# A change to a kernel

A Trainium2 kernel in raw Bass. Each change is traced through the code before it is run; then its result is given, and at the end why.

## The inputs

From the reference program:

~~~python
kernel_name = 'mk_xattn_seq_d4_seqx_r8_b6ff55'
~~~

The reference program's inputs, by name, type and shape:

~~~text
x: float32 [2, 512, 128]
ctx_768: float32 [2, 77, 96]
mask_BxS_bf0: bool [2, 512]
mask_BxS2_bf0: bool [2, 77]
L0_xattn_ln1_w: float32 [128]
L0_xattn_ln1_b: float32 [128]
L0_xattn_qkv_w: float32 [128, 384]
L0_xattn_qkv_b: float32 [384]
L0_xattn_proj_w: float32 [128, 128]
L0_xattn_proj_b: float32 [128]
L0_xattn_ln2_w: float32 [128]
L0_xattn_ln2_b: float32 [128]
L0_xattn_q_w: float32 [128, 128]
L0_xattn_q_b: float32 [128]
L0_xattn_k_w: float32 [96, 128]
L0_xattn_k_b: float32 [128]
L0_xattn_v_w: float32 [96, 128]
L0_xattn_v_b: float32 [128]
L0_xattn_out_w: float32 [128, 128]
L0_xattn_out_b: float32 [128]
L0_xattn_ln3_w: float32 [128]
L0_xattn_ln3_b: float32 [128]
L0_xattn_mlp1_w: float32 [128, 512]
L0_xattn_mlp1_b: float32 [512]
L0_xattn_mlp2_w: float32 [512, 128]
L0_xattn_mlp2_b: float32 [128]
L1_xattn_Wq: float32 [128, 128]
L1_xattn_bq: float32 [128]
L1_xattn_Wk: float32 [96, 128]
L1_xattn_bk: float32 [128]
L1_xattn_Wv: float32 [96, 128]
L1_xattn_bv: float32 [128]
L1_xattn_Wo: float32 [128, 128]
L1_xattn_bo: float32 [128]
L1_xattn_ln_g: float32 [128]
L1_xattn_ln_b: float32 [128]
L1_xattn_W1: float32 [128, 512]
L1_xattn_b1: float32 [512]
L1_xattn_W2: float32 [512, 128]
L1_xattn_b2: float32 [128]
L2_xattn_ln1_g: float32 [128]
L2_xattn_ln1_b: float32 [128]
L2_xattn_ln2_g: float32 [128]
L2_xattn_ln2_b: float32 [128]
L2_xattn_ln3_g: float32 [128]
L2_xattn_ln3_b: float32 [128]
L2_xattn_sa_wq: float32 [128, 1024]
L2_xattn_sa_wk: float32 [128, 1024]
L2_xattn_sa_wv: float32 [128, 1024]
L2_xattn_sa_wo: float32 [1024, 128]
L2_xattn_sa_bo: float32 [128]
L2_xattn_ca_wq: float32 [128, 1024]
L2_xattn_ca_wk: float32 [96, 1024]
L2_xattn_ca_wv: float32 [96, 1024]
L2_xattn_ca_wo: float32 [1024, 128]
L2_xattn_ca_bo: float32 [128]
L2_xattn_ff_w1: float32 [128, 1024]
L2_xattn_ff_b1: float32 [1024]
L2_xattn_ff_w2: float32 [512, 128]
L2_xattn_ff_b2: float32 [128]
L3_xattn_ln1_g: float32 [128]
L3_xattn_ln1_b: float32 [128]
L3_xattn_ln2_g: float32 [128]
L3_xattn_ln2_b: float32 [128]
L3_xattn_ln3_g: float32 [128]
L3_xattn_ln3_b: float32 [128]
L3_xattn_a1_wq: float32 [128, 1024]
L3_xattn_a1_wk: float32 [128, 1024]
L3_xattn_a1_wv: float32 [128, 1024]
L3_xattn_a1_wo: float32 [1024, 128]
L3_xattn_a1_bo: float32 [128]
L3_xattn_a2_wq: float32 [128, 1024]
L3_xattn_a2_wk: float32 [96, 1024]
L3_xattn_a2_wv: float32 [96, 1024]
L3_xattn_a2_wo: float32 [1024, 128]
L3_xattn_a2_bo: float32 [128]
L3_xattn_ff_w1: float32 [128, 1024]
L3_xattn_ff_b1: float32 [1024]
L3_xattn_ff_w2: float32 [512, 128]
L3_xattn_ff_b2: float32 [128]
~~~

## The kernel

This version passes the check below. Parts that the changes do not touch are left out, as marked.

~~~python
from contextlib import ExitStack
import concourse.bass as bass
from concourse import mybir
F32 = mybir.dt.float32
F32R = mybir.dt.float32r
BF16 = mybir.dt.bfloat16
U8 = mybir.dt.uint8
ALU = mybir.AluOpType
ACT = mybir.ActivationFunctionType
AX = mybir.AxisListType
P = 128
B = 2
T = 512
D = 128
N = B * T
TILES = N // P
QT = T // P
S = 77
SP_ = 78
DC = 96
H = 16
HS = 8
HB = 64
F = 512
FT = F // P
QUADS = H // 4
PAIRS = H // 2
ROWS = 32
# ... lines 29 to 38 left out
for _n, _k in (("l0m", FT), ("l1m", FT), ("l2m", 2 * FT), ("l3m", 2 * FT),
               ("l0saq", QUADS), ("l0sak", QUADS), ("l0caq", QUADS), ("l0cak", QUADS),
               ("l1caq", QUADS), ("l1cak", QUADS), ("nselq", 1), ("nselk", 1)):
# ... lines 42 to 47 left out
WTS = {}
_c = 0
LOADS = [("l0sa",), ("l0ca", "l0m"), ("l1ca", "l1m"), ("l2m",), ("l3m",)]
LOAD_AT = []
for _g in LOADS:
# ... lines 53 to 59 stand in the diff
            WTS[_n + "1"] = _c
            _c += F if _n in ("l0m", "l1m") else 2 * F
            WTS[_n + "2"] = _c
            _c += F
LOAD_AT.append(_c)
NWTS = _c
class Item:
# ... lines 67 to 73 left out
    def slot(self):
# ... lines 75 to 77 left out
    def free(self):
        return self._value(self.c // 2 + 1, self.step // 2)
# ... lines 80 to 83 left out
def count(c, n, per):
    a, m, i = n
    return c + per * a if i is None else i * (per * m) + (c + per * a)
class Small:
    def __init__(self, name, causal, ctx, masked, into, base):
        self.name, self.causal, self.ctx, self.masked, self.into = name, causal, ctx, masked, into
        self.kt = 1 if ctx else QT
# ... lines 91 to 112 stand in the diff
                sched[u] += [("M", n + 1, k) for k in range(ms * (u - 1) // last, ms * u // last)]
            sched[last + 1].append(("T", n + 1, 0))
        if n + 2 < QUADS:
            sched[min(last + 2, len(sched) - 1)].append(("Q", n + 2, 0))
            sched[min(last + 3, len(sched) - 1)].append(("K", n + 2, 0))
        return sched
class Big:
    ctx, kt, kw, g, ms = False, QT, P, B * QT, B * QT
    np = 3 + ms + 1
    PREP = [0, 2] + list(range(4, np + 2))
    FIN = [1, 3]
    T = np - 1
    def __init__(self, name, base):
        self.name = name
        self.item0, self.unit0, self.o0 = base["item"], base["unit"], base["o"]
# ... lines 128 to 148 left out
class Cross(Big):
    ctx, kt, kw, g, ms = True, 1, S, B, B
    np = 6
    PREP = [1, 2, 3, 4, 5, 7]
    FIN = [0, 6]
    T = 5
class Norm:
    def __init__(self, name, src, base, split=False):
# ... lines 157 to 172 left out
    base = dict(item=0, unit=0, o=0, qk=0, mrow=0, hi=0, w=0, big_end=None)
# ... lines 174 to 194 left out
def program(nc, x_in, ctx_in, tmask_row, tmask_col, cmask_row, cmask_col, cols_in, rows_in, wts_in, big_in, out):
    sections = plan()
    with ExitStack() as ctx:
        def sb(name, shape, dt=F32):
            return ctx.enter_context(nc.sbuf_tensor(name, shape, dt))
        def sem(name):
            return ctx.enter_context(nc.semaphore(name))
# ... lines 202 to 208 left out
        wts = sb("wts", [P, NWTS])
        ident = sb("ident", [P, P])
# ... lines 211 to 214 left out
        tm8 = sb("tm8", [1, N], U8)
        tc8 = sb("tc8", [P, TILES], U8)
        cm8 = sb("cm8", [1, B * SP_], U8)
# ... lines 218 to 230 stand in the diff
        vb = sb("vb", [P, 2, TILES, 2, HB + 1])
        bigw = sb("bigw", [P, 2, 4, P])
        h_hi, h_lo = q1[:, 0, 0, :], q1[:, 0, 1, :]
        g_hi, g_lo = k1[:, 0, 0, 0:2 * B * SP_], k1[:, 0, 1, 0:2 * B * SP_]
        mrow = q1[0:HB + 1, 1, 0, :]
        kz = sb("kz", [P, 2, B * SP_])
        sel = sb("sel", [HB + 1, 2, SP_], F32R)
# ... lines 238 to 253 stand in the diff
        st = ctx.enter_context(nc.psum_tensor("st", [P, 2, 512], F32))
        oacc = ctx.enter_context(nc.psum_tensor("oacc", [P, 2, 512], F32))
        work = [ctx.enter_context(nc.psum_tensor(f"work{i}", [P, 2, 512], F32)) for i in range(2)]
        x_loaded = sem("x_loaded")
        consts_loaded = sem("consts_loaded")
        wts_loaded = [sem(f"wts_loaded{i}") for i in range(len(LOADS))]
        wqkv_loaded = [sem("wqkv_loaded0"), sem("wqkv_loaded1")]
        wo_loaded = [sem("wo_loaded0"), sem("wo_loaded1")]
        made = sem("made")
        masks_made = sem("masks_made")
        work_full = sem("work_full")
        work_free = [sem("work_free0"), sem("work_free1")]
# ... lines 266 to 272 stand in the diff
        qk_done = sem("qk_done")
        v_done = sem("v_done")
        mrow_done = sem("mrow_done")
        var_done = sem("var_done")
        std_done = sem("std_done")
# ... lines 278 to 284 stand in the diff
        def _(sp):
            sp.dma_start(x_res[:], x_in.rearrange("(t p) d -> p t d", p=P)).then_inc(x_loaded, 16)
            for dst, src in ((cols[:], cols_in), (rows[:], rows_in), (ctxT[:], ctx_in), (tm8[:], tmask_row),
                             (tc8[:], tmask_col), (cm8[:], cmask_row), (cc8[0:S, :], cmask_col)):
                sp.dma_start(dst, src).then_inc(consts_loaded, 16)
# ... lines 290 to 292 left out
            def move_max_rows(s):
                for n in range(QUADS):
                    it = s.items["T", n, 0]
                    sp.wait_ge(work_free[it.slot], it.free())
                    sp.dma_start(qs[ROW_MAX:P:ROWS, n % 2, :].bitcast(F32), mT[:, :].bitcast(F32)).then_inc(mrow_done, 16)
            def load_pairs(s):
                wq, wk, wv, wo = big_in[s.name]
                kr = DC if s.ctx else D
                def load(n, buf, before):
                    at = n[0] * P if n[2] is None else n[2] * (n[1] * P) + n[0] * P
                    if before is not None:
                        sp.wait_ge(work_full, s.prep(before, s.T).full())
                    sp.dma_start(bigw[:, buf, 0, :], wq[bass.ds(at, P), :] if s.ctx else
                                 wq[:, bass.ds(at, P)]).then_inc(wqkv_loaded[buf], 16)
                    sp.dma_start(bigw[0:kr, buf, 1, :], wk[:, bass.ds(at, P)]).then_inc(wqkv_loaded[buf], 16)
# ... lines 308 to 326 left out
            sp.wait_ge(work_free[last.slot], last.free())
# ... lines 328 to 330 left out
        def _(pool):
            pool.memset(ident[:], 0.0).then_inc(made, 1)
            pool.memset(ident_bf[:], 0.0).then_inc(made, 1)
            pool.memset(after_q[:], 0.0).then_inc(made, 1)
            pool.memset(after_k[:], 0.0).then_inc(made, 1)
            pool.memset(mask_sel[:], 0.0).then_inc(made, 1)
            pool.wait_ge(made, 5)
            for m in (ident, ident_bf):
                pool.affine_select(out=m[:], in_=m[:], compare_op=ALU.not_equal, fill=1.0, base=0,
                                   pattern=[[-1, P]], channel_multiplier=1).then_inc(made, 1)
            pool.affine_select(out=after_q[:], in_=after_q[:], compare_op=ALU.is_ge, fill=-BIG, base=0,
                               pattern=[[-1, P]], channel_multiplier=1).then_inc(made, 1)
            pool.affine_select(out=after_k[:], in_=after_k[:], compare_op=ALU.is_ge, fill=-BIG, base=0,
                               pattern=[[1, P]], channel_multiplier=-1).then_inc(made, 1)
            for j in range(4):
                pool.memset(mask_sel[0:1, ROWS * j + ROW_MASK:ROWS * j + ROW_MASK + 1], 1.0).then_inc(made, 1)
            pool.memset(q1[:].bitcast(F32), 0.0).then_inc(made, 1)
# ... lines 348 to 356 stand in the diff
            pool.memset(sel[HB:HB + 1, 1, :].bitcast(F32), 1.0).then_inc(made, 1)
# ... lines 358 to 364 stand in the diff
        def _(pe):
            def open_item(it):
                if not it.first():
                    pe.wait_ge(work_free[it.slot], it.vacant())
                return work[it.slot]
            def taken(it):
                pe.wait_ge(work_free[it.slot], it.free())
            def norm(s):
                for k in range(2):
# ... lines 374 to 384 left out
                    mm.then_inc(work_full, 1)
# ... lines 386 to 391 left out
            def transpose_out(it):
                w = open_item(it)
                for t in range(TILES):
                    mm = pe.transpose(w[:, t // QT, (t % QT) * P:(t % QT + 1) * P], on[:, t, :], ident[:])
                mm.then_inc(work_full, 1)
            def project_out(it, before, wo):
                w = open_item(it)
                if before.slot != it.slot:
                    taken(before)
                for t in range(TILES):
                    mm = pe.matmul(w[:, t // QT, (t % QT) * P:(t % QT + 1) * P], onT[:, t * P:(t + 1) * P],
                                   wo, start=True, stop=True)
                mm.then_inc(work_full, 1)
# ... lines 405 to 414 left out
            def small(s):
                kr = DC if s.ctx else D
                wv = wts[0:kr, WTS[s.name + "v"]:WTS[s.name + "v"] + D]
                def prepare(item):
                    what, n, k = item
# ... lines 420 to 423 left out
                    elif what == "K":
                        w = open_item(it)
                        wk = wts[0:kr, WTS[s.name + "k"] + n * P:WTS[s.name + "k"] + (n + 1) * P]
# ... lines 427 to 433 left out
                    elif what == "M":
# ... lines 435 to 438 left out
                        if s.ctx:
                            for i in range(2):
                                q0 = b * T + (2 * part + i) * P
                                mm = pe.matmul(w[:, i, 0:4 * SP_], qs[:, buf, q0:q0 + P],
                                               ks[buf][:, :, b * SP_:(b + 1) * SP_], start=True, stop=True)
                        else:
                            keys, q0 = (qt + 1) * P, b * T + qt * P
                            for hh in range(2):
                                pe.matmul(w[:, hh, 0:keys], qs[:, buf, q0:q0 + P],
                                          ks[buf][:, 2 * part + hh, b * T:b * T + keys], start=True, stop=False,
# ... lines 449 to 454 stand in the diff
                        w = open_item(it)
                        for t in range(TILES):
# ... lines 457 to 463 stand in the diff
                    if g:
                        pe.wait_ge(exp_done, g)
                    q0 = kt * P if s.causal else 0
                    kc = (b * T + kt * P) if not s.ctx else b * SP_
                    for hh in range(2):
                        mm = pe.matmul(st[0:s.kw, hh, q0:T], ks[buf][:, 2 * hp + hh, kc:kc + s.kw],
                                       qs[:, buf, b * T + q0:(b + 1) * T], start=True, stop=not s.causal,
                                       skip_group_check=True)
                        if s.causal:
# ... lines 473 to 521 stand in the diff
                        mm = pe.matmul(oacc[:, h, t * (HB + 1):(t + 1) * (HB + 1)],
                                       prob[0:s.kw, slot, h, t * P:(t + 1) * P],
                                       vb[0:s.kw, buf, (b * QT + kt) if not s.ctx else b, h, :],
                                       start=(kt == 0 and t == 0), stop=(kt == s.kt - 1), skip_group_check=True)
                if kt == s.kt - 1:
# ... lines 527 to 533 stand in the diff
                    project_out(s.fin(n, 1), s.fin(n, 0), bigw[:, buf, 3, :])
            def max_rows(s, n):
                taken(s.prep(n, s.T - 1))
                taken(s.prep(n, s.T - 2))
# ... lines 538 to 540 left out
                mm.then_inc(work_full, 1)
            def big(s):
                def prepare(n, buf, k):
                    wq, wk, wv = bigw[:, buf, 0, :], bigw[:, buf, 1, :], bigw[:, buf, 2, :]
                    it = s.prep(n, k)
                    if k == s.T:
                        max_rows(s, n)
                        return
                    if k == 0:
                        pe.wait_ge(wqkv_loaded[buf], s.loaded(n, 48))
                    if k == 2:
                        values(it, wv, False)
                        return
                    w = open_item(it)
                    if k < 2:
                        mm = both_halves(w, wq if k == 0 else wk, hT)
                    else:
                        if k == 3:
                            taken(s.prep(n, 1))
                            if s.prep(n, 0).slot != s.prep(n, 1).slot:
                                taken(s.prep(n, 0))
                        b, t = divmod(k - 3, QT)
                        q0 = b * T + t * P
                        for h in range(2):
                            mm = pe.matmul(w[:, h, :], q1[:, buf, h, q0:q0 + P],
                                           k1[:, buf, h, b * T:(b + 1) * T], start=True, stop=True)
                    mm.then_inc(work_full, 1)
                def scores(n, buf, g):
                    b, kt = divmod(g, s.kt)
                    if g == 0:
                        taken(s.prep(n, s.T))
                    pe.wait_ge(exp_done, count(s.unit0 + g, n, s.g))
# ... lines 573 to 578 left out
                    mm.then_inc(st_full, 1)
                def body(n, buf, first, last):
                    nxt, prev, other = shift(n, 1), shift(n, -1), 1 - buf
                    with_unit = [[0, "A"], [], [1], ["O"], [2, 3], [4, 5], [6, 7, 8], [9, 10]]
                    for g in range(s.g):
# ... lines 584 to 586 left out
                        for k in with_unit[g]:
# ... lines 588 to 590 left out
                            elif not last:
                                prepare(nxt, other, k)
                    weigh(s, n, buf, s.g - 2)
# ... lines 594 to 600 stand in the diff
                finish(s, (PAIRS - 1, 0, None), 1, 0)
                finish(s, (PAIRS - 1, 0, None), 1, 1)
            def cross(s):
                def prepare(n, buf, k):
                    it = s.prep(n, k)
                    if k == 0:
                        pe.wait_ge(wqkv_loaded[buf], s.loaded(n, 48))
                        w = open_item(it)
                        mm = pe.matmul(w[:, 0, 0:B * SP_], bigw[0:DC, buf, 1, :], ctxT[:], start=True, stop=True)
                    elif k == 1:
                        values(it, bigw[0:DC, buf, 2, :], True)
                        return
                    elif k == 2:
                        taken(s.prep(n, 0))
                        w = open_item(it)
                        mm = pe.matmul(w[:, 0, 0:2 * B * SP_], bigw[:, buf, 0, :], kz[:].rearrange("p h c -> p (h c)"),
                                       start=True, stop=True)
                    elif k < s.T:
                        b = k - 3
                        w = open_item(it)
                        if b == 0:
                            taken(s.prep(n, 2))
                        for t in range(QT):
                            q0 = b * T + t * P
                            mm = pe.matmul(w[:, t // 2, (t % 2) * 2 * SP_:(t % 2 + 1) * 2 * SP_], h_hi[:, q0:q0 + P],
                                           g_hi.rearrange("p (h b c) -> p b h c", h=2, b=B)[:, b], start=True, stop=True)
                    else:
                        max_rows(s, n)
                        return
                    mm.then_inc(work_full, 1)
# ... lines 631 to 710 left out
        def _(act):
            def filled(it):
                act.wait_ge(work_full, it.full())
                return work[it.slot]
            def norm(s):
# ... lines 716 to 718 left out
                for k in range(2):
# ... lines 720 to 722 left out
                    if s.name:
                        g, b = COLS[s.name + "g"], COLS[s.name + "b"]
                        ins = act.activation(dst, w[:, 0, :], ACT.Identity, bias=cols[:, b:b + 1], scale=cols[:, g:g + 1])
                        if s.split:
                            ins = act.activation(h_hi[:, k * T:(k + 1) * T], w[:, 0, :], ACT.Identity,
                                                 bias=cols[:, b:b + 1], scale=cols[:, g:g + 1])
                    else:
                        ins = act.activation(dst, w[:, 0, :], ACT.Copy)
                    ins.then_inc(work_free[it.slot], 1)
            def take_out(it):
                w = filled(it)
                act.activation(onT[:], w[:, :, :], ACT.Copy).then_inc(work_free[it.slot], 1)
            def small(s):
                def prepare(item):
                    what, n, _ = item
                    it = s.items[item]
                    if what in "QK":
                        k = "QK".index(what)
                        j = s.qk0 + 2 * n + k
                        w = filled(it)
                        if j >= 2:
                            act.wait_ge(qk_done, j - 1)
                        c = COLS[s.name + what.lower()] + n
                        if k == 1 and s.ctx:
                            dst, src = full[:, j % 2, 0:B * SP_], w[:, 0, 0:B * SP_]
                        else:
                            dst, src = full[:, j % 2, :], w[:, :, :]
                        act.activation(dst, src, ACT.Identity, bias=cols[:, c:c + 1])
                        rounded = half[:, j % 2, 0:dst.shape[-1]].bitcast(F32R)
                        act.activation(rounded, src, ACT.Identity, bias=cols[:, c:c + 1]).then_inc(work_free[it.slot], 1)
                    elif what == "T":
                        w = filled(it)
# ... lines 755 to 772 stand in the diff
                               scale=HB ** -0.5).then_inc(exp_done, 1)
            def big(s):
                def prepare(n, buf, k):
                    it = s.prep(n, k)
                    w = filled(it)
                    if k < 2:
                        dst = q2 if k == 0 else k1
                        act.activation(dst[0:HB, buf, 0, :], w[0:HB, :, :], ACT.Copy).then_inc(hi_done, 1)
                        act.activation(dst[HB:P, buf, 1, :], w[HB:P, :, :], ACT.Copy).then_inc(hi_done, 1)
                    elif k == 2:
                        act.activation(vb[:, buf, :, :, 0:HB], w[:, :, :].rearrange("p b (t h d) -> p (b t) h d", h=2, d=HB),
                                       ACT.Copy).then_inc(work_free[it.slot], 1)
# ... lines 785 to 791 stand in the diff
                    nxt, prev, other = shift(n, 1), shift(n, -1), 1 - buf
                    with_unit = {0: 0, 2: 1, 4: 2}
                    for g in range(s.g):
# ... lines 795 to 803 left out
            def cross(s):
                def prepare(n, buf, k):
                    it = s.prep(n, k)
                    w = filled(it)
                    if k == 0:
                        act.activation(kz[0:HB, 0, :], w[0:HB, 0, 0:B * SP_], ACT.Copy)
                        act.activation(kz[HB:P, 1, :], w[HB:P, 0, 0:B * SP_], ACT.Copy).then_inc(work_free[it.slot], 1)
                    elif k == 1:
                        act.activation(vb[0:S, buf, 0:B, :, 0:HB], w[0:S, :, 0:D].rearrange("p b (h d) -> p b h d", h=2),
                                       ACT.Copy).then_inc(work_free[it.slot], 1)
                    elif k == 2:
                        act.activation(g_hi, w[:, 0, 0:2 * B * SP_], ACT.Copy).then_inc(hi_done, 2)
                    else:
                        act.activation(mrow, w[0:HB + 1, :, :], ACT.Copy).then_inc(work_free[it.slot], 1)
# ... lines 818 to 861 left out
        def _(dve):
            steps = [0]
            def link(ins):
                steps[0] += 1
                ins.then_inc(vec, 1)
                dve.wait_ge(vec, steps[0])
            def filled(it):
                dve.wait_ge(work_full, it.full())
                return work[it.slot]
            def row(name, k=TILES):
                return rows[:, ROWV[name], :].unsqueeze(1).to_broadcast([P, k, D])
            def tiles(ap):
                return ap.rearrange("p b (t d) -> p (b t) d", d=D)
            def norm(s, add):
                if s.name:
                    src = x_res if s.src == "x" else att
                    for t in range(TILES):
                        ins = dve.bn_stats(stats[:, t, :], src[:, t, :])
                    link(ins)
                    for t in range(TILES):
                        ins = dve.bn_aggr(mv[:, t, :], stats[:, t, :])
                    ins.then_inc(var_done, 1)
                    dve.wait_ge(std_done, norm_no[s.name] + 1)
                    link(dve.reciprocal(rstd[:], std[:]))
                    for t in range(TILES):
                        ins = dve.tensor_scalar(z[:, t, :], src[:, t, :], mv[:, t, 0:1], rstd[:, t:t + 1],
                                                ALU.subtract, ALU.mult)
                        if t % QT == QT - 1:
                            ins.then_inc(z_done, 1)
# ... lines 891 to 893 left out
            def add_out(it, into, name=None):
                w = filled(it)
                if into == "x":
                    ins = dve.tensor_tensor(x_res[:], x_res[:], tiles(w[:, :, :]), ALU.add)
                else:
                    ins = dve.tensor_tensor(att[:], tiles(w[:, :, :]), row(name), ALU.add)
                ins.then_inc(work_free[it.slot], 1)
                dve.wait_ge(work_free[it.slot], it.free())
            def small(s):
                it = s.items["V", 0, 0]
                w = filled(it)
# ... lines 905 to 918 stand in the diff
                        w_ = N if k == 0 or not s.ctx else B * SP_
                        c = COLS["nselq" if k == 0 else "nselk"]
                        it = s.items["QK"[k], n, 0]
                        dve.wait_ge(work_free[it.slot], it.free())
                        for h in range(4 if k else 1):
                            r = slice(h * ROWS, (h + 1) * ROWS) if k else slice(0, P)
                            dst = ks[n % 2][r, h, 0:w_] if k else qs[:, n % 2, :]
                            ins = dve.scalar_tensor_tensor(dst, half[r, j % 2, 0:w_], cols[r, c:c + 1],
                                                           full[r, j % 2, 0:w_], ALU.mult, ALU.add)
                        ins.then_inc(qk_done, 1)
                def largest(n, k):
# ... lines 930 to 932 left out
                    if s.ctx:
                        src = w[:, :, 0:4 * SP_].rearrange("p t (h c) -> p t h c", c=SP_)[..., 0:S]
                        dst = mneg[:, b * QT + 2 * part:b * QT + 2 * part + 2, 0:4]
                    else:
# ... lines 937 to 947 stand in the diff
                for n in range(QUADS):
                    if n + 1 < QUADS:
                        split(n + 1)
                    for u, items in enumerate(s.with_units(n)):
# ... lines 952 to 960 stand in the diff
                o = oacc[:, :, 0:QT * (HB + 1)].rearrange("p h (t c) -> p h t c", t=QT)
                r = recip[:].rearrange("p a t h -> p (a t h)")[:, 0:2 * QT].rearrange("p (h t) -> p h t", h=2)
                dve.reciprocal(r, o[:, :, :, HB]).then_inc(vec, 1)
                dve.wait_ge(vec, count(steps0 + b + 1, n, 2))
# ... lines 965 to 971 stand in the diff
                dve.tensor_tensor(x_res[:], x_res[:], tiles(w[:, :, :]), ALU.add).then_inc(work_free[it.slot], 1)
                dve.wait_ge(work_free[it.slot], it.free())
            def big(s):
                steps0 = steps[0]
                def prepare(n, buf, k):
                    it = s.prep(n, k)
                    if k < 2:
                        dve.wait_ge(hi_done, count(2 * (s.hi0 + k + 1), n, 4))
                        w = work[it.slot]
                        for h, r in ((0, slice(0, HB)), (1, slice(HB, P))):
                            other = slice(HB, P) if h == 0 else slice(0, HB)
                            if k == 0:
                                hi, lo = q2[r, buf, h, :], q1[other, buf, h, :]
                            else:
                                hi, lo = k1[r, buf, h, :], k2[r, buf, h, :]
                            dve.tensor_tensor(lo.rearrange("p (b c) -> p b c", b=2), w[r, :, :],
                                              hi.rearrange("p (b c) -> p b c", b=2).bitcast(F32), ALU.subtract)
                            ins = dve.tensor_copy(q1[r, buf, h, :] if k == 0 else k1[other, buf, h, :], hi)
                        ins.then_inc(work_free[it.slot], 1)
                    else:
                        w = filled(it)
# ... lines 993 to 999 stand in the diff
                    nxt, prev, other = shift(n, 1), shift(n, -1), 1 - buf
                    if not last:
                        prepare(nxt, other, 0)
# ... lines 1003 to 1013 left out
            def cross(s):
                steps0 = steps[0]
                before = Item(s.item0 - 1)
                dve.wait_ge(work_free[before.slot], before.free())
                dve.tensor_tensor(h_lo, hT[:], h_hi.bitcast(F32), ALU.subtract).then_inc(h_split, 1)
                def prepare(n, k):
                    it = s.prep(n, k)
                    if k == 2:
                        dve.wait_ge(hi_done, count(2 * (s.hi0 + 1), n, 2))
                        w = work[it.slot]
                        dve.tensor_tensor(g_lo, w[:, 0, 0:2 * B * SP_], g_hi.bitcast(F32),
                                          ALU.subtract).then_inc(work_free[it.slot], 1)
                    else:
                        w = filled(it)
                        b = k - 3
                        src = w[:, :, 0:4 * SP_].rearrange("p a (t h c) -> p a t h c", t=2, h=2)[..., 0:S]
                        dst = mneg[:, b * QT:(b + 1) * QT, 0:HB + 1:HB].rearrange("p (a t) h -> p a t h", a=2)
                        dve.tensor_reduce(dst, src, AX.X, ALU.max, negate=True).then_inc(work_free[it.slot], 1)
# ... lines 1032 to 1047 left out
            def mlp(s):
                if s.gated:
                    for f in range(FT):
                        it, g = s.up(f), s.gate(f)
                        w = filled(it)
                        dve.wait_ge(work_free[g.slot], g.free())
                        c = COLS[s.name] + f
                        dve.scalar_tensor_tensor(actT[:, f, :].rearrange("p (b c) -> p b c", b=2), w[:, :, :], cols[:, c:c + 1],
                                                 gbuf[:, f % 2, :].rearrange("p (b c) -> p b c", b=2), ALU.add,
                                                 ALU.mult).then_inc(work_free[it.slot], 1)
                add_out(s.out(), "x")
            norm_no = {s.name: i for i, s in enumerate([s for s in sections if isinstance(s, Norm) and s.name])}
            z_count, _ = counts(sections)
# ... lines 1061 to 1070 stand in the diff
            adds = {"l0n1": ["l0sao"], "l0n2": ["l0cao"], "l0n3": ["l0b2"], "l1n": ["att", "l1b2"],
                    "l2n1": ["l2sao"], "l2n2": ["l2cao"], "l2n3": ["l2b2"],
                    "l3n1": ["l3sao"], "l3n2": ["l3cao"], "l3n3": ["l3b2"], None: []}
            for s in sections:
# ... lines 1075 to 1084 left out
def counts(sections):
    z_count, v_count, z, v = {}, {}, 0, 0
    for s in sections:
        if isinstance(s, Norm) and s.name:
# ... lines 1089 to 1095 stand in the diff
    import numpy as np
    import concourse.bacc as bacc
    from concourse import mybir as mb
    from concourse.bass_utils import run_bass_kernel_spmd as run
# ... lines 1100 to 1109 left out
        v = f[src].reshape(-1, P).T
        cols[:, COLS[name]:COLS[name] + v.shape[1]] = v
    def blocks(w):
        out = np.zeros(w.shape[:-1] + (H, ROWS), np.float32)
# ... lines 1114 to 1123 stand in the diff
        cols[:, COLS[name]:COLS[name] + QUADS] = v.reshape(QUADS, P).T
    l0 = "L0_xattn_"
    l1 = "L1_xattn_"
    qkv_w, qkv_b = f[l0 + "qkv_w"], f[l0 + "qkv_b"]
# ... lines 1128 to 1134 left out
    wts = np.zeros((P, NWTS), np.float32)
    for name, (wq, wk, wv, wo, bq, bk, bv, bo) in small.items():
        bias_cols(name + "q", bq, ROW_MASK)
# ... lines 1138 to 1144 stand in the diff
                      ("l2b2", "L2_xattn_ff_b2"), ("l3b2", "L3_xattn_ff_b2")):
        rows[:, ROWV[name]] = f[src]
    for name, w1, w2 in (("l0m", l0 + "mlp1_w", l0 + "mlp2_w"), ("l1m", l1 + "W1", l1 + "W2"),
# ... lines 1148 to 1184 left out
~~~

## The check

Each version is built for the chip and then run in the instruction-level simulator with its race detector on. The run must end, and the outputs must be finite and agree with the reference within bounds. A version can fail by a data race, a semaphore race, a deadlock, NaN or inf, wrong values, a read of memory that it has not written, or a refusal by the build. The simulator fills memory that was never written with NaN and refuses most reads of bytes that still belong to an earlier tile.

## Change 1, to the kernel above

~~~diff
--- before.py
+++ after.py
@@ -53,7 +53,7 @@
     LOAD_AT.append(_c)
     for _n in _g:
         if _n.endswith("a"):
-            for _p, _k in (("q", QUADS * P), ("k", QUADS * P), ("v", D), ("o", QUADS * D)):
+            for _p, _k in (("q", QUADS * P), ("k", QUADS * P), ("v", D), ("o", D)):
                 WTS[_n + _p] = _c
                 _c += _k
         else:
@@ -91,22 +91,24 @@
         self.kw = S if ctx else P
         self.m_list = ([(b, tp, None) for b in range(B) for tp in range(2)] if ctx else
                        [(b, hp, qt) for b in range(B) for hp in range(2) for qt in range(QT)])
-        self.units = [(b, hp, kt) for b in range(B) for hp in range(2) for kt in range(self.kt)]
+        self.units = [(b, kt, hp) for b in range(B) for kt in range(self.kt) for hp in range(2)]
         self.first = [("V", 0, 0), ("Q", 0, 0), ("K", 0, 0)] + [("M", 0, k) for k in range(len(self.m_list))] \
             + [("T", 0, 0), ("Q", 1, 0), ("K", 1, 0)]
         order = list(self.first)
         for n in range(QUADS):
             order += sum(self.with_units(n), [])
-        order += [("O", 0, 0)]
+        order += [("N", QUADS - 1, 0), ("A", 0, 0), ("O", 0, 0)]
         self.items = {k: Item(base["item"] + i) for i, k in enumerate(order)}
         self.unit0, self.o0, self.qk0, self.mrow0 = base["unit"], base["o"], base["qk"], base["mrow"]
         base["item"] += len(order)
         base["unit"] += QUADS * len(self.units)
-        base["o"] += QUADS * 4
+        base["o"] += QUADS * 2
         base["qk"] += QUADS * 2
         base["mrow"] += QUADS
     def with_units(self, n):
         sched = [[] for _ in self.units]
+        if n:
+            sched[1].append(("N", n - 1, 0))
         if n + 1 < QUADS:
             ms, last = len(self.m_list), 2 if self.ctx else 11
             for u in range(1, last + 1):
@@ -218,13 +220,15 @@
         cc8 = sb("cc8", [P, B], U8)
         tmask = sb("tmask", [1, N], BF16)
         cmask = sb("cmask", [1, B * SP_], BF16)
+        tkeep = sb("tkeep", [P, TILES])
+        ckeep = sb("ckeep", [P, B])
         stats = sb("stats", [P, TILES, 6])
         mv = sb("mv", [P, TILES, 2])
         std = sb("std", [P, TILES])
         rstd = sb("rstd", [P, TILES])
         q1 = sb("q1", [P, 2, 2, N], F32R)
         k1 = sb("k1", [P, 2, 2, N], F32R)
-        with nc.sbuf_tensor("vs", [P, TILES, H, ROWS], F32) as vs, nc.sbuf_tensor("os_", [P, QUADS, N], F32) as os_:
+        with nc.sbuf_tensor("vs", [P, TILES, H, ROWS], F32) as vs:
             pass
         q2 = sb("q2", [P, 2, 2, N], F32R)
         k2 = sb("k2", [P, 2, 2, N], F32R)
@@ -238,16 +242,16 @@
         full = sb("full", [P, 2, N])
         qs = sb("qs", [P, 2, N], F32R)
         ks = [q1[:].rearrange("p a h n -> p (a h) n"), k1[:].rearrange("p a h n -> p (a h) n")]
-        keep_t = sb("keep_t", [P, TILES, ROWS])
-        keep_c = sb("keep_c", [P, B, ROWS])
-        keep_1 = sb("keep_1", [P, B, ROWS])
         mT = sb("mT", [4, N], F32R)
         mneg = sb("mneg", [P, TILES, HB + 2])
         prob = sb("prob", [P, 2, 2, T])
+        vb_flat = vb[:].rearrange("p a t h c -> p (a t h c)")
+        probs = [prob[:, 0], prob[:, 1]] + [vb_flat[:, i * 2 * T:(i + 1) * 2 * T].rearrange("p (h q) -> p h q", h=2)
+                                            for i in range(2)]
+        recip4 = sb("recip4", [P, TILES, 4])
         recip = sb("recip", [P, 2, QT, 2])
         on = z
         onT = sb("onT", [P, N])
-        rden = onT[:].rearrange("p (b c) -> p b c", b=2)
         gbuf = full
         actT = sb("actT", [P, FT, N])
         half = actT
@@ -266,7 +270,7 @@
         st_full = sem("st_full")
         exp_done = sem("exp_done")
         o_full = sem("o_full")
-        o_normed = sem("o_normed")
+        o_taken = sem("o_taken")
         hi_done = sem("hi_done")
         big_ready = sem("big_ready")
         h_split = sem("h_split")
@@ -278,7 +282,7 @@
         z_done = sem("z_done")
         vec = sem("vec")
         stored = sem("stored")
-        MADE = 23
+        MADE = 21
         small_end = [s for s in sections if isinstance(s, Small)][-1].items["O", 0, 0]
         block = ctx.enter_context(nc.Block())
         @block.sync
@@ -348,9 +352,7 @@
             pool.memset(k1[:].bitcast(F32), 0.0).then_inc(made, 1)
             pool.memset(vs[:], 0.0).then_inc(made, 1)
             pool.memset(mneg[:], 0.0).then_inc(made, 1)
-            pool.memset(vb[:], 1.0).then_inc(made, 1)
             pool.memset(kz[:], 0.0).then_inc(made, 1)
-            pool.memset(keep_1[:], 1.0).then_inc(made, 1)
             pool.memset(sel[:].bitcast(F32), 0.0).then_inc(made, 1)
             pool.wait_ge(made, MADE - 2)
             pool.memset(sel[0:1, 0, :].bitcast(F32), 1.0).then_inc(made, 1)
@@ -358,7 +360,8 @@
             pool.wait_ge(work_full, small_end.full())
             pool.memset(q2[:].bitcast(F32), 0.0).then_inc(big_ready, 1)
             pool.memset(k2[:].bitcast(F32), 0.0).then_inc(big_ready, 1)
-            pool.wait_ge(big_ready, 2)
+            pool.memset(vb[:], 1.0).then_inc(big_ready, 1)
+            pool.wait_ge(big_ready, 3)
             pool.memset(k2[HB:HB + 1, :, 0, :].bitcast(F32), 1.0).then_inc(big_ready, 1)
             pool.memset(k2[0:1, :, 1, :].bitcast(F32), 1.0).then_inc(big_ready, 1)
         @block.tensor
@@ -449,6 +452,12 @@
                                           skip_group_check=True)
                                 mm = pe.matmul(w[:, hh, qt * P:keys], ident_bf[:], after_q[:], start=False, stop=True,
                                                skip_group_check=True)
+                    elif what == "N":
+                        w = open_item(it)
+                        pe.wait_ge(o_taken, s.o0 + 2 * n + 2)
+                        for t in range(TILES):
+                            mm = pe.transpose(w[:, t // QT, (t % QT) * P:(t % QT + 1) * P], onT[:, t * P:(t + 1) * P],
+                                              ident[:])
                     else:
                         for k in (1, 2):
                             taken(s.items["M", n, len(s.m_list) - k])
@@ -457,7 +466,7 @@
                             mm = pe.transpose(w[0:4, t // QT, (t % QT) * P:(t % QT + 1) * P], mneg[:, t, 0:4], ident[:])
                     mm.then_inc(work_full, 1)
                 def scores(n, u):
-                    b, hp, kt = s.units[u]
+                    b, kt, hp = s.units[u]
                     buf, g = n % 2, s.unit0 + n * len(s.units) + u
                     if u == 0:
                         pe.wait_ge(mrow_done, 16 * (s.mrow0 + n + 1))
@@ -473,49 +482,45 @@
                             mm = pe.matmul(st[:, hh, q0:q0 + P], ident_bf[:], after_k[:], start=False, stop=True,
                                            skip_group_check=True)
                     mm.then_inc(st_full, 1)
-                def weigh_small(n, u):
-                    b, hp, kt = s.units[u]
-                    g = s.unit0 + n * len(s.units) + u
-                    o = s.o0 + 4 * n + 2 * b + hp
+                def weigh_small(n, pair):
+                    b, kt, _ = s.units[2 * pair]
+                    g = s.unit0 + n * len(s.units) + 2 * pair
+                    o = s.o0 + 2 * n + b
                     t = (b * QT + kt) if not s.ctx else b
-                    pe.wait_ge(exp_done, g + 1)
-                    if kt == 0 and o:
-                        pe.wait_ge(o_normed, max(o - 1, s.o0))
+                    pe.wait_ge(exp_done, g + 2)
+                    if kt == 0 and o >= 2:
+                        pe.wait_ge(o_taken, o - 1)
                     q0 = kt * P if s.causal else 0
-                    keep = keep_c if s.masked and s.ctx else keep_t if s.masked else keep_1
-                    for i in range(4):
-                        hh = i % 2
-                        stationary = vs[0:s.kw, t, 4 * n + 2 * hp + hh, :] if i < 2 else keep[0:s.kw, t, :]
-                        mm = pe.matmul(oacc[i * ROWS:(i + 1) * ROWS, hp, q0:T], stationary, prob[0:s.kw, g % 2, hh, q0:T],
+                    for j in range(4):
+                        mm = pe.matmul(oacc[j * ROWS:(j + 1) * ROWS, b, q0:T], vs[0:s.kw, t, 4 * n + j, :],
+                                       probs[(g + j // 2) % 4][0:s.kw, j % 2, q0:T],
                                        start=(kt == 0), stop=(kt == s.kt - 1), skip_group_check=True,
-                                       tile_position=(0, i * ROWS))
+                                       tile_position=(0, j * ROWS))
                     if kt == s.kt - 1:
                         mm.then_inc(o_full, 1)
                 values(s.items["V", 0, 0], wv, s.ctx)
                 for item in s.first[1:]:
                     prepare(item)
-                pe.wait_ge(v_done, v_count[s.name])
+                taken(s.items["V", 0, 0])
+                if s.masked:
+                    pe.wait_ge(v_done, v_count[s.name])
                 for n in range(QUADS):
                     for u, items in enumerate(s.with_units(n)):
                         scores(n, u)
                         for item in items:
                             prepare(item)
-                        if u:
-                            weigh_small(n, u - 1)
-                    weigh_small(n, len(s.units) - 1)
-                w = open_item(s.items["O", 0, 0])
-                pe.wait_ge(o_normed, s.o0 + 4 * QUADS)
-                for t in range(TILES):
-                    for n in range(QUADS):
-                        c = WTS[s.name + "o"] + n * D
-                        mm = pe.matmul(w[:, t // QT, (t % QT) * P:(t % QT + 1) * P], os_[:, n, t * P:(t + 1) * P],
-                                       wts[:, c:c + D], start=(n == 0), stop=(n == QUADS - 1))
-                mm.then_inc(work_full, 1)
+                        if u and u % 2 == 0:
+                            weigh_small(n, u // 2 - 1)
+                    weigh_small(n, len(s.units) // 2 - 1)
+                prepare(("N", QUADS - 1, 0))
+                taken(s.items["N", QUADS - 1, 0])
+                transpose_out(s.items["A", 0, 0])
+                project_out(s.items["O", 0, 0], s.items["A", 0, 0], wts[:, WTS[s.name + "o"]:WTS[s.name + "o"] + D])
             def weigh(s, n, buf, g):
                 b, kt = divmod(g, s.kt)
                 pe.wait_ge(exp_done, count(s.unit0 + g + 1, n, s.g))
                 if kt == 0:
-                    pe.wait_ge(o_normed, count(s.o0 + b, n, 2))
+                    pe.wait_ge(o_taken, count(s.o0 + b, n, 2))
                 slot = (s.unit0 + g) % 2
                 for h in range(2):
                     for t in range(QT):
@@ -527,7 +532,7 @@
                     mm.then_inc(o_full, 1)
             def finish(s, n, buf, k):
                 if k == 0:
-                    pe.wait_ge(o_normed, count(s.o0 + 2, n, 2))
+                    pe.wait_ge(o_taken, count(s.o0 + 2, n, 2))
                     transpose_out(s.fin(n, 0))
                 else:
                     pe.wait_ge(wo_loaded[buf], s.loaded(n, 16))
@@ -594,7 +599,7 @@
                     if not last:
                         prepare(nxt, other, s.T)
                     weigh(s, n, buf, s.g - 1)
-                pe.wait_ge(big_ready, 4)
+                pe.wait_ge(big_ready, 5)
                 for k in range(s.np):
                     prepare((0, 0, None), 0, k)
                 pair_steps(pe, body)
@@ -755,18 +760,25 @@
                         if n or s.mrow0:
                             act.wait_ge(mrow_done, 16 * (s.mrow0 + n))
                         act.activation(mT[:, :], w[0:4, :, :], ACT.Copy).then_inc(work_free[it.slot], 1)
+                def take(n, b):
+                    act.wait_ge(o_full, s.o0 + 2 * n + b + 1)
+                    act.activation(onT[:, b * T:(b + 1) * T], oacc[:, b, :], ACT.Copy).then_inc(o_taken, 1)
                 for item in s.first:
                     prepare(item)
                 for n in range(QUADS):
                     for u, items in enumerate(s.with_units(n)):
-                        b, hp, kt = s.units[u]
+                        b, kt, hp = s.units[u]
                         g = s.unit0 + n * len(s.units) + u
                         q0 = kt * P if s.causal else 0
                         act.wait_ge(st_full, g + 1)
-                        act.activation(prob[0:s.kw, g % 2, :, q0:T], st[0:s.kw, :, q0:T], ACT.Exp,
+                        act.activation(probs[g % 4][0:s.kw, :, q0:T], st[0:s.kw, :, q0:T], ACT.Exp,
                                        scale=HS ** -0.5).then_inc(exp_done, 1)
                         for item in items:
                             prepare(item)
+                        if u == s.kt * 2 + (0 if s.ctx else 1):
+                            take(n, 0)
+                    take(n, 1)
+                take_out(s.items["A", 0, 0])
             def exp_unit(s, n, g):
                 act.wait_ge(st_full, count(s.unit0 + g + 1, n, s.g))
                 act.activation(prob[0:s.kw, (s.unit0 + g) % 2, :, :], st[0:s.kw, :, :], ACT.Exp,
@@ -785,7 +797,7 @@
                     else:
                         act.activation(q2[HB:HB + 1, buf, 0, :], w[0:1, :, :], ACT.Copy)
                         act.activation(q2[0:1, buf, 1, :], w[HB:HB + 1, :, :], ACT.Copy).then_inc(work_free[it.slot], 1)
-                act.wait_ge(big_ready, 4)
+                act.wait_ge(big_ready, 5)
                 for k in (0, 1, 2, s.T):
                     prepare((0, 0, None), 0, k)
                 def body(n, buf, first, last):
@@ -905,14 +917,17 @@
                 kw, vt = (S, B) if s.ctx else (P, TILES)
                 src = (w[0:S, :, 0:D] if s.ctx else tiles(w[:, :, :])).rearrange("p t (h d) -> p t h d", d=HS)
                 bias = rows[0:kw, ROWV[s.name + "v"], :].rearrange("p (h d) -> p h d", d=HS)
+                dve.memset(vs[0:kw, 0:vt, :, HS:HS + 1], 1.0)
                 for t in range(vt):
                     ins = dve.tensor_tensor(vs[0:kw, t, :, 0:HS], src[:, t], bias, ALU.add)
                 ins.then_inc(work_free[it.slot], 1)
                 dve.wait_ge(work_free[it.slot], it.free())
-                keep = keep_c if s.ctx and s.masked else keep_t if s.masked else keep_1
-                for t in range(vt):
-                    ins = dve.tensor_scalar(vs[0:kw, t, :, 0:HS], vs[0:kw, t, :, 0:HS], keep[0:kw, t, 0:1], None, ALU.mult)
-                ins.then_inc(v_done, 1)
+                if s.masked:
+                    keep = ckeep if s.ctx else tkeep
+                    for t in range(vt):
+                        ins = dve.tensor_scalar(vs[0:kw, t, :, 0:HS + 1], vs[0:kw, t, :, 0:HS + 1], keep[0:kw, t:t + 1],
+                                                None, ALU.mult)
+                    ins.then_inc(v_done, 1)
                 def split(n):
                     for k in range(2):
                         j = s.qk0 + 2 * n + k
@@ -937,11 +952,14 @@
                         src = w[:, :, 0:(qt + 1) * P]
                         dst = mneg[:, b * QT + qt, 2 * part:2 * part + 2]
                     dve.tensor_reduce(dst, src, AX.X, ALU.max, negate=True).then_inc(work_free[it.slot], 1)
-                def divide_small(n, b, hp):
-                    dve.wait_ge(o_full, s.o0 + 4 * n + 2 * b + hp + 1)
-                    link(dve.reciprocal(rden[0:HB, hp, :], oacc[HB:P, hp, :]))
-                    dve.tensor_tensor(os_[hp * HB:(hp + 1) * HB, n, b * T:(b + 1) * T], oacc[0:HB, hp, :], rden[0:HB, hp, :],
-                                      ALU.mult).then_inc(o_normed, 1)
+                def divide_small(n):
+                    it = s.items["N", n, 0]
+                    w = tiles(filled(it)[:, :, :]).rearrange("p t (h c) -> p t h c", c=ROWS)
+                    r = recip4[:]
+                    link(dve.reciprocal(r, w[..., HS]))
+                    dst = on[:, :, n * ROWS:(n + 1) * ROWS].rearrange("p t (h c) -> p t h c", c=HS)
+                    dve.tensor_tensor(dst, w[..., 0:HS], r.unsqueeze(3).to_broadcast([P, TILES, 4, HS]),
+                                      ALU.mult).then_inc(work_free[it.slot], 1)
                 split(0)
                 for k in range(len(s.m_list)):
                     largest(0, k)
@@ -952,9 +970,9 @@
                         for item in items:
                             if item[0] == "M":
                                 largest(n + 1, item[2])
-                        if u and s.units[u - 1][2] == s.kt - 1:
-                            divide_small(n, *s.units[u - 1][0:2])
-                    divide_small(n, *s.units[-1][0:2])
+                            elif item[0] == "N":
+                                divide_small(n - 1)
+                divide_small(QUADS - 1)
                 add_out(s.items["O", 0, 0], s.into, s.name + "o")
             def divide(s, steps0, n, b):
                 dve.wait_ge(o_full, count(s.o0 + b + 1, n, 2))
@@ -965,7 +983,7 @@
                 for h in range(2):
                     ins = dve.tensor_tensor(on[:, b * QT:(b + 1) * QT, h * HB:(h + 1) * HB], o[:, h, :, 0:HB],
                                             r[:, h, :].unsqueeze(2).to_broadcast([P, QT, HB]), ALU.mult)
-                ins.then_inc(o_normed, 1)
+                ins.then_inc(o_taken, 1)
             def sum_out(s, n):
                 it = s.fin(n, 1)
                 w = filled(it)
@@ -993,7 +1011,7 @@
                         dve.tensor_reduce(mneg[:, k - 3, 0:HB + 1:HB], w[:, :, :], AX.X, ALU.max,
                                           negate=True).then_inc(work_free[it.slot], 1)
                 ms = list(range(3, 3 + s.ms))
-                dve.wait_ge(big_ready, 4)
+                dve.wait_ge(big_ready, 5)
                 for k in [0, 1] + ms:
                     prepare((0, 0, None), 0, k)
                 def body(n, buf, first, last):
@@ -1061,10 +1079,8 @@
             dve.wait_ge(consts_loaded, 16 * 7)
             dve.tensor_scalar(tmask[:], tm8[:], -BIG, None, ALU.mult).then_inc(masks_made, 1)
             dve.tensor_scalar(cmask[:], cm8[:], -BIG, None, ALU.mult).then_inc(masks_made, 1)
-            dve.tensor_scalar(keep_t[:], tc8[:].unsqueeze(2).to_broadcast([P, TILES, ROWS]), -1.0, 1.0, ALU.mult,
-                              ALU.add).then_inc(masks_made, 1)
-            dve.tensor_scalar(keep_c[0:S], cc8[0:S, :].unsqueeze(2).to_broadcast([S, B, ROWS]), -1.0, 1.0, ALU.mult,
-                              ALU.add).then_inc(masks_made, 1)
+            dve.tensor_scalar(tkeep[:], tc8[:], -1.0, 1.0, ALU.mult, ALU.add).then_inc(masks_made, 1)
+            dve.tensor_scalar(ckeep[0:S, :], cc8[0:S, :], -1.0, 1.0, ALU.mult, ALU.add).then_inc(masks_made, 1)
             dve.wait_ge(masks_made, 4)
             dve.wait_ge(made, MADE)
             dve.wait_ge(x_loaded, 16)
@@ -1089,7 +1105,7 @@
             z_count[s.name] = z
             z += 2
         if isinstance(s, Small):
-            v += 1
+            v += s.masked
             v_count[s.name] = v
     return z_count, v_count
 def kernel(**a):
@@ -1114,10 +1130,6 @@
         for r in range(3):
             out[..., r * HS:(r + 1) * HS] = w.reshape(w.shape[:-1] + (H, HS))
         return out.reshape(w.shape[:-1] + (H * ROWS,))
-    def out_blocks(w):
-        out = np.zeros((QUADS, 4, ROWS, D), np.float32)
-        out[:, :, 0:HS] = w.reshape(QUADS, 4, HS, D)
-        return out.reshape(QUADS, P, D).transpose(1, 0, 2).reshape(P, QUADS * D)
     def bias_cols(name, b, ones_row):
         v = blocks(b).reshape(H, ROWS)
         v[:, ones_row] = 1.0
@@ -1138,7 +1150,7 @@
         bias_cols(name + "k", bk, ROW_MAX)
         rows[:, ROWV[name + "v"]] = bv
         rows[:, ROWV[name + "o"]] = bo
-        for p, w in (("q", blocks(wq)), ("k", blocks(wk)), ("v", wv), ("o", out_blocks(wo))):
+        for p, w in (("q", blocks(wq)), ("k", blocks(wk)), ("v", wv), ("o", wo)):
             wts[0:w.shape[0], WTS[name + p]:WTS[name + p] + w.shape[1]] = w
     for name, src in (("l2sao", "L2_xattn_sa_bo"), ("l2cao", "L2_xattn_ca_bo"), ("l3sao", "L3_xattn_a1_bo"),
                       ("l3cao", "L3_xattn_a2_bo"), ("l0b2", "L0_xattn_mlp2_b"), ("l1b2", "L1_xattn_b2"),
~~~

### Trace

1. The diff, hunk by hunk.
 - WTS: the "o" block shrinks to D columns.
 - `Small`: units reordered to (b, kt, hp). New items "N" and "A". `base["o"]` grows by 2 per quad.
 - SBUF: `tkeep`, `ckeep` and `recip4` are new. `os_`, `keep_*` and `rden` go. `probs` has two slots in `prob` and two in `vb_flat`.
 - `o_normed` becomes `o_taken`. `MADE` is 21.
 - Pool: the `vb` memset moves behind `small_end`, and `big_ready` ends at 5.
 - PE: item N transposes `onT`. `weigh_small` handles four heads of one (b, kt) into bank `b` of `oacc`. The ending becomes N, A, O.
 - Act: `take` copies `oacc` to `onT`, and `take_out` is added.
 - DVE: a ones column in `vs`, the mask multiply only if masked, `divide_small` once per quad from PSUM item N, and two `divide_small` calls removed from the unit loop.
 - Host: `out_blocks` goes and `v` counts masked sections only.

2. Counts. Two `made` increments are removed (vb, keep_1), so 23 - 2 = 21. `big_ready` gets 3 memsets, a wait for 3, then 2 more: 5, which every printed wait uses. `masks_made` still gets 4.

3. Space. `vs` takes 8·16·32·4 = 16384 B, and `q2`, placed over it, also takes 16384 B. `os_` lay where `k2` lies anyway. The keep buffers lost exceed the small ones added, so there is no growth.

4. Do `probs` slots 2 and 3 fit? `vb` has 2·8·2·65 = 2080 elements, and two slots need 2048. The pool fills `vb` with 1.0 only after `pool.wait_ge(work_full, small_end.full())`, behind the last PE read, and Act's Big writes wait for `big_ready` 5. Clean.

5. Is a probability slot overwritten early? Exp of unit 4 waits `st_full` from scores(4). PE issues weigh pair 0 at u=2, before scores(4), and the Trainium skill's TensorE page says MATMULs complete in program order. Units 2 and 3 use the other two slots. Closed by `act.wait_ge(st_full, g + 1)`.

6. `oacc`. For o = o0+2n+b, bank b was last used by o-2, and PE waits `o_taken` ≥ o-1, so that copy is done. The four tiles write four quadrants of one bank with their own `start`, and at kt=0 they cover 0:T. All 128 rows are written before `take` reads. Act reading bank 0 meets PE writing only bank 1.

7. `onT`. `take(n,0)` writes it after `o_full` from a weigh that PE issues after N(n-1) at u=1. `take_out` waits for A, which PE issues after N3. Both are ordered after the transposes.

8. Does Act deadlock at `take(n,0)`? Self attention: it stands after unit 9's items, and PE issues the last weigh of b=0 (pair 3) at u=8. Context: it stands after unit 2's items, and PE issues pair 0 at u=2. N at u=1 waits for o0+2n, which the preceding `take(n-1,1)` supplies. No cycle appears.

9. `vs` column 8: memset to 1.0, then the adds into 0:8 with an increment and a wait on `work_free`, then the mask over 0:9. PE waits `taken(V)`, plus `v_done` if masked. The transpose puts numerators at c=0..7 and the denominator at c=8. `divide_small` reads one PSUM tensor and one SBUF tensor, which is legal. `recip4` is linked before use. `on` receives 32 columns per n.

10. Removed block: the old DVE loop ended each quad with `divide_small(n, *s.units[-1][0:2])`, whose first line was `dve.wait_ge(o_full, s.o0 + 4 * n + 2 * b + hp + 1)`. That wait held DVE until the last weigh of quad n, hence behind every scores of quad n. What now replaces it before the next `split`?

11. At n=1, DVE starts with `split(2)`, which writes `qs[:, n % 2, :]`, i.e. `qs[:, 0, :]`, and `ks[0]`. Quad 0's scores read `qs[:, buf, ...]` and `ks[buf]` with buf=0: the same bytes. The waits in `split(2)` are only `dve.wait_ge(work_free[it.slot], it.free())` for items Q2 and K2.

12. Schedule of l0sa, self attention with kt=4 and 16 units: `last` = 11. For n=0, T1 is at u=12, Q2 at min(13,15)=13 and K2 at min(14,15)=14. PE issues scores(0,13), Q2, scores(0,14), K2, (weigh pair 6), scores(0,15). Thus the release of Q2 orders `split(2)` only after scores 13, and K2 only after scores 14.

13. Do DVE's remaining quad 0 items hold it back? They are M items, the last at u=11. N does not exist for n=0, and T, Q and K are evacuated by Act. DVE therefore reaches `split(2)` early and wakes when Act releases Q2.

14. Does PE hold scores(0,14) or scores(0,15) before the split? It waits on `exp_done`, supplied by Act, and nothing there refers to `qk_done` for j=4 or 5. Act's K2 (j=5) waits `qk_done` ≥ 4, met by the K1 split. So the DVE write of `qs[:, 0, :]` and PE's reads for units 14 and 15 (b=1, kt=3) are unordered both ways. The write of `ks[0]` is likewise unordered with scores 15. N(0), where DVE next synchronises with the end of quad 0, stands at u=1 of n=1, after `split(2)`.

15. Context sections: Q and K of n+2 both fall at u=3, after scores(3), the last unit, so K and Q release after all reads there. The hole is in self attention, for n=1 and again for n=2 with `split(3)` on buffer 1.

16. Finding. The removed divide carried the only wait protecting `qs`/`ks` from reuse. The overlap comes in the first attention section and the orders are missing on every schedule. Any stale or new-quad values in scores would come after the detector's report. The other places closed. The forecast is a data race on `qs` between DVE's `split(2)` and PE's scores of quad 0.

Verdict before the run: it fails with a data race (chance of passing: 5 in 100).

### Result

The version failed with a data race.

~~~text
RaceCondition: Single-core race (core 0)
WRITE(qs) without proper synchronization with prior op READ(qs) which is PE instruction #257, but this WRITE is only synchronized with PE instructions through #254.
Prior Instruction I-738 :  PE Matmult out=[dt.float32@st_set+896:[[1024, 128], [1, 128]]] in=[dt.float32r@qs_set+896:[[2048, 128], [1, 128]], dt.float32r@q1_set+1920:[[4096, 128], [1, 128]]] start_tensor_calc=True stop_tensor_calc=False tile_size=(128, 128) tile_position=(0, 0) 
Current Instruction I-6013 : DVE TensorScalarPtr wait:S[work_free1]>=21 out=[dt.float32r@qs_set:[[2048, 128], [1, 1024]]] in=[dt.float32@actT_set:[[4096, 128], [1, 1024]], dt.float32@cols_set+68:[[70, 128], [1, 1]], dt.float32@full_set:[[2048, 128], [1, 1024]]] op0=AluOpType.mult reverse0=False op1=AluOpType.add reverse1=False apply_transpose=False is_tensor_scalar_addr=False is_scalar_tensor_tensor=True is_tensor_tensor_scan=False negate_second_output=False  update:S[qk_done]++1
~~~

## Trying a fix

Steps 10 to 14 found this: the DVE write is `split(2)` on `qs[:, 0, :]`, woken by `work_free1` at 21; PE #257 reads `qs` offset 896 and `q1` offset 1920, unit 14 with `hh` 1. DVE needs the previous quad's last `st_full`.

~~~diff
--- before.py
+++ after.py
@@ -966,4 +966,6 @@
                 for n in range(QUADS):
                     if n + 1 < QUADS:
+                        if n:
+                            dve.wait_ge(st_full, s.unit0 + n * len(s.units))
                         split(n + 1)
                     for u, items in enumerate(s.with_units(n)):
~~~

The count equals the last `scores` of quad n-1, the last reader of buffer (n+1) % 2, so both `qs` and `ks` are covered. PE finishes that quad needing only M and N evacuations already done by DVE, plus Act and the earlier split, so no cycle appears. All `st_full` increments come from PE in order. No semaphore or space is added. The remaining risk is a hidden fault in left-out lines or in the new N path. Chance of passing: 86 in 100.

The patched version failed with a data race.

~~~text
RaceCondition: Single-core race (core 0)
WRITE(recip4) without proper synchronization with prior op READ(recip4) which is DVE instruction #137, but this WRITE is only synchronized with DVE instructions through #136.
Prior Instruction I-6103 : DVE TensorTensor wait:S[vec]>=6 out=[dt.float32@z_set+64:[[1024, 128], [128, 8], [1, 32]]] in=[dt.float32@work1_set:[[1024, 128], [32, 32], [1, 8]], dt.float32@recip4_set:[[32, 128], [1, 32], [0, 8]]] op=AluOpType.mult  update:S[work_free1]++1
Current Instruction I-6105 : DVE Reciprocal wait:S[work_full]>=83 out=[dt.float32@recip4_set:[[32, 128], [1, 32]]] in=[dt.float32@work0_set+8:[[1024, 128], [32, 32]]]  update:S[vec]++1
~~~

### A second try, on top of the first

The first fault is gone, and one that it hid shows: the message now names only `recip4`. I-6103 writes `z` from offset 64, 2 * `ROWS`, so it is `divide_small(2)`, reading `recip4` and freeing `work1`. I-6105 is the reciprocal of `divide_small(3)` on `work0`. Quad 3's schedule holds no M, T, Q or K, so the last two N items are neighbours in different slots. PE may fill N3 without waiting for N2's release, and `work_full` at 83 tells DVE nothing of instruction #137. `link` orders only the read behind the reciprocal; nothing orders the next write behind the read. The change brought this in with its single `recip4`. DVE must see its own multiply finish, as `add_out` does. Waiting inside `divide_small` covers every quad and section.

~~~diff
--- before.py
+++ after.py
@@ -961,4 +961,5 @@
                     dve.tensor_tensor(dst, w[..., 0:HS], r.unsqueeze(3).to_broadcast([P, TILES, 4, HS]),
                                       ALU.mult).then_inc(work_free[it.slot], 1)
+                    dve.wait_ge(work_free[it.slot], it.free())
                 split(0)
                 for k in range(len(s.m_list)):
~~~

The wait counts the multiply's own increment, so the next reciprocal follows the read of `recip4`, and the following norm's writes to `z` follow the divide as well. DVE waits only for its own earlier instruction, whose slot count is complete at that point, so no deadlock arises and no total changes. Still open are the context sections and the handover to `big`, which the run has not confirmed; a third hidden hazard there is the main risk. Chance of passing: 82 in 100.

The patched version passed the check.

The run confirms that both reported races are gone in the simulator; the version was not run on a chip. The patch cures them; it makes DVE's next instruction, whatever it is, wait for the divide, and a wait before the next reciprocal would also do. The first try's "needing only" leaves out SP: `scores` also has `pe.wait_ge(mrow_done, 16 * (s.mrow0 + n + 1))`. The second wait was not tested alone. The bodies of `slot`, `vacant` and `_value` are left out, so the second try's slots and counts are read from their uses and from the message.

## Why change 1 failed

The rule comes from the messages: a DVE write such as these two must be synchronized with the earlier read, on another engine or on the same one. Before the change, the `o_full` wait at the end of each quad gave `split(n + 1)` that order for `qs` and `ks`. For the second race, `link` makes DVE wait only for the reciprocal; the next reciprocal must also be ordered after the multiply's read.

For the first race a chip is exposed too (not run): the Trainium skill's architecture page calls unsynced concurrent access to the same memory a real hazard, and `scores(0, 15)` waits for an exponential that Act issues after Q2's release. No run shows whether a chip would meet the second race.

The trace in hindsight. The trace's forecast was right for the first message. Step 1's "removed from the unit loop" fits only one of the two calls: the other stood after that loop, at the end of each quad, as step 10 says. Step 16 is too wide in "the only wait protecting `qs`/`ks` from reuse": the `work_free` waits on Q2 and K2 still cover reads through scores 13 and 14, as step 12 itself says; the removed wait was the only one covering the rest. The `ks[0]` hazard in step 14 is closed by the same `st_full` wait. Step 16's "The other places closed" is false: step 9 covers only the read of `recip4` after its write, and the second message shows the next write unordered with that read. The first race hid it. Step 3's placement of `q2` over `vs` is inferred from allocation order.

To carry over. When a change moves or removes a semaphore wait, list what that wait also held back. There, and for each reused buffer that the change adds, check that the next write to the buffer, double or single, is ordered, directly or through other waits, after the last read of the old contents, not only after an item issued before that read. Check this for reads and writes on one engine as well.
